# A change to a kernel

A Trainium2 kernel in raw Bass for eight cores. Each change is traced through the code before it is run; then its result is given, and at the end why.

## The inputs

From the reference program:

~~~python
kernel_name = 'mk_recurrent_d1_jaxref_2048_3e6a37'
~~~

The reference program's inputs, by name, type and shape, before any split over the cores:

~~~text
L0_attn_x: float32 [8, 2048, 2048]
L0_attn_Wq: float32 [2048, 4096]
L0_attn_Wk: float32 [2048, 1024]
L0_attn_Wv: float32 [2048, 512]
L0_attn_Wo: float32 [2048, 2048]
L0_attn_lq1: float32 [16, 128]
L0_attn_lq2: float32 [16, 128]
L0_attn_lk1: float32 [16, 128]
L0_attn_lk2: float32 [16, 128]
L0_attn_rms_w: float32 [128]
L0_ffn_w_up: float32 [4096, 2048]
L0_ffn_w_down: float32 [2048, 4096]
~~~

## The kernel

This version passes the check below. Parts that the changes do not touch are left out, as marked.

~~~python
import itertools
import numpy as np
import ml_dtypes
import concourse.bass as bass
import concourse.mybir as mybir
from concourse.bass_utils import run_bass_kernel_spmd
from concourse.alu_op_type import AluOpType as AO
from contextlib import ExitStack
F32 = mybir.dt.float32
BF16 = mybir.dt.bfloat16
I8 = mybir.dt.int8
W8 = mybir.dt.float8e4
AF = mybir.ActivationFunctionType
AX = mybir.AxisListType.X
T = 2048
E = 2048
H = 16
KVH = 4
NEG = -1e34
LAM = 0.8 - 0.6 * float(np.exp(-0.3 * 0))
CR = 1.0 - LAM
IFF = 4096
NE = E // 128
# ... lines 24 to 30 stand in the diff
    ang = th[:, None] * np.arange(T, dtype=np.float64)[None, :]
    cos, sin = np.cos(ang), np.sin(ang)
    tri = np.where(np.arange(128)[None, :] > np.arange(128)[:, None],
                   NEG, 0.0).astype(ml_dtypes.bfloat16)
    ii, jj = np.meshgrid(np.arange(128), np.arange(128), indexing="ij")
    v = (ii & jj).astype(np.int64)
    par = np.zeros((128, 128), dtype=np.int64)
    while v.max() > 0:
        par ^= (v & 1)
        v >>= 1
    h128 = np.where(par == 0, 1.0, -1.0)
    return {"cos": cos.astype(np.float32), "sin": sin.astype(np.float32), "tri": tri,
            "h128b": h128.astype(ml_dtypes.bfloat16),
            "nh128b": (-h128).astype(ml_dtypes.bfloat16),
# ... lines 45 to 60 left out
        self.sem, self.n = sem, 0
# ... lines 62 to 65 left out
def build_program():
    nc = bass.Bass("TRN2", target_bir_lowering=False)
    dt = lambda n, sh, ty, kind: nc.dram_tensor(n, sh, ty, kind=kind).ap()
    x = dt("x", [T, E], F32, "ExternalInput")
# ... lines 70 to 76 left out
    cosd = dt("cosd", [128, T], F32, "ExternalInput")
    sind = dt("sind", [128, T], F32, "ExternalInput")
# ... lines 79 to 89 left out
    out = dt("out", [T, E], F32, "ExternalOutput")
    xq_h = dt("xq_h", [128, NE * T], BF16, "Internal")
    qk_h = dt("qk_h", [20, 128, 2, T], BF16, "Internal")
    xnT_h = dt("xnT_h", [128, NE * T], BF16, "Internal")
    attT_h = dt("attT_h", [128, H * T], BF16, "Internal")
    s_h = dt("s_h", [T, E], BF16, "Internal")
    wu8_h = dt("wu8_h", [128, 32, 16, 128], W8, "Internal")
    wd8_h = dt("wd8_h", [128, 4, 32, 512], W8, "Internal")
    with ExitStack() as st:
        sbuf = lambda n, sh, ty: st.enter_context(nc.sbuf_tensor(n, sh, ty))
        sem = lambda n: st.enter_context(nc.semaphore(n))
# ... lines 101 to 109 left out
        tri_s = sbuf("tri_s", [128, 128], BF16)
# ... lines 111 to 113 left out
        idn_s = sbuf("idn_s", [128, 128], BF16)
# ... lines 115 to 118 left out
        epsidn_s = sbuf("epsidn_s", [128, 128], F32)
# ... lines 120 to 122 left out
        with ExitStack() as pa:
            with ExitStack() as px:
                xn = px.enter_context(nc.sbuf_tensor("xn", [128, 16, T], BF16, side="right"))
# ... lines 126 to 132 left out
def _lambda(nc, sem, dve, g):
    loaded, mul, mm, ex, sub, rep = (sem("l_" + n) for n in
                                     ("ld", "mul", "mm", "ex", "sub", "rep"))
    with ExitStack() as ph:
        sb = lambda n, sh: ph.enter_context(nc.sbuf_tensor(n, sh, F32))
        pt = lambda n: ph.enter_context(nc.psum_tensor(n, [128, 512], F32))
        l = [sb(f"lam_l{i}", [128, 16]) for i in range(4)]
        row1, row2, lamrow = sb("row1", [1, 16]), sb("row2", [1, 16]), sb("lamrow", [1, 16])
        p0, p1, p2 = pt("p0"), pt("p1"), pt("p2")
        loads = [(g["tri_s"], g["trid"]), (g["h128b_s"], g["h128bd"]),
                 (g["h128f_s"], g["h128fd"]), (g["idn_s"], g["idnd"]),
                 (g["onr"], g["ones_rd"]), (g["onc"], g["ones_cd"]),
                 (g["rms_s"], g["rmswd"]), (g["eps1_s"], g["eps1d"]),
                 (g["ones_s"], g["onesd"]), (g["epsidn_s"], g["epsidnd"]),
                 (g["idf_s"], g["idfd"]), (g["nh128b_s"], g["nh128bd"])] + list(zip(l, g["lqk"]))
        with nc.Block() as blk:
            @blk.sync
            def _(e):
# ... lines 151 to 153 left out
            def _(e):
# ... lines 155 to 157 left out
                e.wait_ge(ex, 1)
                dve(e, e.tensor_sub(lamrow[:, :], row1[:, :], row2[:, :]))
                e.tensor_scalar(lamrow[:, :], lamrow[:, :], float(LAM), -1.0, AO.add,
                                AO.mult).then_inc(sub, 1)
            @blk.tensor
            def _(e):
# ... lines 164 to 172 left out
            def _(e):
                e.wait_ge(mm, 1)
                e.activation(row1[:, :], p0[0:1, 0:16], AF.Exp)
                e.activation(row2[:, :], p1[0:1, 0:16], AF.Exp).then_inc(ex, 1)
                e.wait_ge(mm, 2)
                e.copy(out=g["neglam"][:, :], in_=p2[:, 0:16]).then_inc(rep, 1)
def _front(nc, sem, dve, xn, g):
    ld = [sem(f"n_ld{i}") for i in range(3)]
    var, sdv, ngd, xnd, tp, xe = (sem("n_" + n) for n in ("var", "sd", "ng", "xn", "tp", "xe"))
    mm, ev, bf, mxd, mt, dgd, rep, qd, cvd = (
        sem("h_" + n) for n in ("mm", "ev", "bf", "mx", "mt", "dg", "rep", "q", "cv"))
    qst = [sem(f"h_qst{i}") for i in range(2)]
    wl = [sem(f"w_ld{i}") for i in range(3)]
    red, col, wmm, rt, wrep = (sem("w_" + n) for n in ("red", "col", "mm", "rt", "rep"))
# ... lines 187 to 189 left out
    with ExitStack() as ph:
        sb = lambda n, sh, ty=F32: ph.enter_context(nc.sbuf_tensor(n, sh, ty))
        two = lambda n, sh, ty=F32: [sb(f"{n}{i}", sh, ty) for i in range(2)]
        pt = lambda n, sh, ty=F32: ph.enter_context(nc.psum_tensor(n, sh, ty))
        xt = [sb(f"xt{i}", [128, 2048]) for i in range(3)]
        bst, mv, sd, rstd, negmr = (two(n, [128, k]) for n, k in
                                    (("bst", 24), ("mv", 2), ("sd", 1), ("rstd", 1), ("negmr", 1)))
# ... lines 197 to 199 left out
        diag = mx
# ... lines 201 to 205 left out
        psT = [pt(f"psNT{i}", [128, 8, 128], BF16) for i in range(2)]
        psH = [pt(f"psNH{i}", [128, 512]) for i in range(4)]
        psX, psR = pt("psNX", [128, 512]), pt("psNR", [128, 512])
        with nc.Block() as blk:
            @blk.gpsimd
            def _(e):
# ... lines 212 to 218 left out
            def _(e):
# ... lines 220 to 239 left out
            def _(e):
                def turn(c):
                    for t in range(4 * c, 4 * c + 4):
                        e.wait_ge(xnd, t + 1)
                        for i in range(2):
                            n = 2 * t + i
                            if n >= 2:
                                e.wait_ge(xe, n - 1)
                            for j in range(8):
                                op = e.transpose(psT[n % 2][:, j, :],
                                                 xnb[t % 2][:, (8 * i + j) * 128:(8 * i + j + 1) * 128],
                                                 g["idn_s"][:, :])
                            op.then_inc(tp, 1)
# ... lines 253 to 264 left out
                def scale(c):
# ... lines 266 to 273 left out
                    e.matmul(psR[:, :], g["ones_s"][:, :], diag[:, :], start=True,
                             stop=True).then_inc(rep, 1)
                turn(0)
                turn(1)
                for c in range(4):
                    hadamard(c)
                    if c + 2 < 4:
                        turn(c + 2)
                    scale(c)
                for k in range(2):
                    e.wait_ge(col, k + 1)
# ... lines 285 to 294 left out
            def _(e):
                def evacuate(t):
                    for i in range(2):
                        e.wait_ge(tp, 2 * t + i + 1)
                        e.copy(out=xn[:, 8 * i:8 * i + 8, t * 128:(t + 1) * 128],
                               in_=psT[i][:, :, :]).then_inc(xe, 1)
                def normalise(c):
                    for t in range(4 * c, 4 * c + 4):
                        p = t % 2
                        e.wait_ge(var, t + 1)
                        e.activation(sd[p][:, :], mv[p][:, 1:2], AF.Sqrt,
                                     bias=g["eps1_s"][:, :]).then_inc(sdv, 1)
                        e.wait_ge(ngd, t + 1)
                        if t >= 2:
                            e.wait_ge(tp, 2 * (t - 1))
                        e.activation(xnb[p][:, :], xt[t % 3][:, :], AF.Identity,
                                     bias=negmr[p][:, :], scale=rstd[p][:, :]).then_inc(xnd, 1)
                        if t % 4:
                            evacuate(t - 1)
                    evacuate(4 * c + 3)
                def half(c):
# ... lines 316 to 330 left out
                half(0)
                for c in range(4):
                    if c + 2 < 4:
                        normalise(c + 2)
                    if c + 1 < 4:
                        half(c + 1)
                    widen(c)
                for k, src in enumerate((psH[2], psH[3], psX)):
# ... lines 339 to 341 left out
            def _(e):
                jobs = iter(range(64))
                def magnitudes(n):
                    for j in itertools.islice(jobs, n):
# ... lines 346 to 348 left out
                def statistics(c):
                    for t in range(4 * c, 4 * c + 5):
# ... lines 351 to 360 left out
                        if t > 4 * c:
# ... lines 362 to 365 left out
                            dve(e, e.reciprocal(rstd[p][:, :], sd[p][:, :]))
                            e.scalar_tensor_tensor(negmr[p][:, :], mv[p][:, 0:1], -1.0, rstd[p][:, :],
                                                   AO.mult, AO.mult).then_inc(ngd, 1)
                            magnitudes(2)
                def last_stage(c):
                    Wc = W[c % 2]
                    for k in range(8):
# ... lines 373 to 377 left out
                        op = e.tensor_tensor(Wc[:, k, :], Wc[:, k, :], psH[n % 4][:, :], AO.add)
# ... lines 379 to 387 left out
                def quantise(c):
# ... lines 389 to 396 left out
                    for i in range(4):
                        op = e.tensor_scalar(diag[:, i * 128:(i + 1) * 128], g["idf_s"][:, :],
                                             rm1[:, i:i + 1], 127.0, AO.mult, AO.mult)
# ... lines 400 to 404 left out
                    for q in range(4):
                        op = e.tensor_tensor(qi[:, 4 * q:4 * q + 4, :], W[c % 2][:, 4 * q:4 * q + 4, :],
                                             psR[:, :].unsqueeze(1).broadcast_to([128, 4, 512]), AO.mult)
# ... lines 408 to 418 left out
                for k in range(2):
                    e.reduce_sum(cols[k][:, :], acc[:, 32 * k:32 * k + 32], axis=AX).then_inc(col, 1)
                for k in range(2):
                    e.wait_ge(wmm, k + 1)
                    dve(e, e.tensor_scalar(ws[k][:, :], psH[k][0:1, 0:1], 1.0 / NW_ELEM, 1e-5,
                                           AO.mult, AO.max))
# ... lines 425 to 429 left out
def _project(nc, sem, dve, xn, vg, g):
    pj, fa, fb, rope, vm, ve, vl, tab, td, tc8 = (
        sem("p_" + n) for n in ("pj", "fa", "fb", "rope", "vm", "ve", "vl", "tab", "td", "tc"))
    ul, tl, ts = ([sem(f"p_{n}{i}") for i in range(4)] for n in ("ul", "tl", "ts"))
    st, xst = [sem(f"p_st{i}") for i in range(2)], sem("p_xst")
    qk_h, wqk, wv, xnT_h = g["qk_h"], g["wqk"], g["wv"], g["xnT_h"]
    rws, wu8, wd8 = (g["rwsu"], g["rwsd"]), g["wu8_h"], g["wd8_h"]
    with ExitStack() as ph:
        sb = lambda n, sh, ty=F32: ph.enter_context(nc.sbuf_tensor(n, sh, ty))
        wu = [sb(f"wu{i}", [128, 16, 256], BF16) for i in range(4)]
        wvs = sb("wvs", [128, 16, 512], BF16)
        cosT, sinT = sb("cosT", [128, T]), sb("sinT", [128, T])
        r1, r2, r3, r4 = ([sb(f"r{k}{i}", [128, 512]) for i in range(2)] for k in range(1, 5))
        qk = [sb(f"qk{i}", [128, 2, T], BF16) for i in range(2)]
# ... lines 444 to 446 left out
        pt = lambda n: ph.enter_context(nc.psum_tensor(n, [128, 512], F32))
        psP = [[pt(f"psP{i}{k}") for k in range(2)] for i in range(3)]
        psV = [pt(f"psV{i}") for i in range(2)]
        UNITS = [5 * gr + i for gr in range(KVH) for i in range(5) if i == 0 or 4 * gr + i - 1 < H1]
        NU, NP, NJ = len(UNITS), 4 * len(UNITS), 128
        SLOTS = [("p", p) for p in range(8)] + [("v", i) for i in range(8)] + \
            [("p", p) for p in range(8, NP)]
        def due(j):
            return 1 + j * (len(SLOTS) - 3) // NJ
# ... lines 456 to 463 left out
        with nc.Block() as blk:
            @blk.sync
            def _(e):
# ... lines 467 to 479 left out
                for j in range(NJ):
                    if j in (16, 32, 48, 64):
                        c = slice(4 * (j // 16 - 1), 4 * (j // 16))
                        e.dma_start(out=xnT_h.rearrange("p (f t) -> p f t", f=16)[:, c, :],
# ... lines 484 to 493 left out
            def _(e):
                def load(u):
                    if u >= 4:
                        e.wait_ge(pj, 8 * (u - 3))
                    for q in range(4):
                        e.dma_start(out=wu[u % 4][:, 4 * q:4 * q + 4, :],
# ... lines 500 to 515 left out
            def _(e):
                def project(p):
                    u, c = p // 4, p % 4
                    if c == 0:
                        e.wait_ge(ul[u % 4], 64 * (u // 4 + 1))
                    for part, free in enumerate((fa, fb)):
                        if p >= 3:
                            e.wait_ge(free, p - 2)
                        for k in range(16):
                            op = e.matmul(psP[p % 3][part][:, :], wu[u % 4][:, k, part * 128:(part + 1) * 128],
                                          xn[:, k, c * 512:(c + 1) * 512], start=(k == 0), stop=(k == 15))
                        op.then_inc(pj, 1)
# ... lines 528 to 536 left out
                for kind, i in SLOTS:
                    if kind == "p":
                        project(i)
# ... lines 540 to 543 left out
            def _(e):
                def ternary(j):
# ... lines 546 to 548 left out
                    e.activation(w8i[j % 4][:, :], w32[j % 4][:, :], AF.Copy,
                                 scale=rws[j // 64][:, :]).then_inc(td, 1)
                j = 0
                for s, (kind, i) in enumerate(SLOTS):
# ... lines 553 to 556 left out
                    while j < NJ and due(j) <= s:
# ... lines 558 to 560 left out
            def _(e):
                def rotate(p):
                    u, c, b = p // 4, p % 4, p % 2
                    (A, B), sl = psP[p % 3], slice(c * 512, (c + 1) * 512)
                    e.wait_ge(pj, 2 * p + 1)
                    e.tensor_tensor(r1[b][:, :], A[:, :], cosT[:, sl], AO.mult)
                    e.tensor_tensor(r3[b][:, :], A[:, :], sinT[:, sl], AO.mult).then_inc(fa, 1)
                    e.wait_ge(pj, 2 * p + 2)
                    e.tensor_tensor(r2[b][:, :], B[:, :], sinT[:, sl], AO.mult)
                    e.tensor_tensor(r4[b][:, :], B[:, :], cosT[:, sl], AO.mult).then_inc(fb, 1)
                    if c == 0 and u >= 2:
                        e.wait_ge(st[u % 2], 16 * (u // 2))
                    e.wait_ge(fb, p + 1)
                    e.tensor_tensor(qk[u % 2][:, 0, sl], r1[b][:, :], r2[b][:, :], AO.subtract)
                    e.tensor_tensor(qk[u % 2][:, 1, sl], r3[b][:, :], r4[b][:, :], AO.add).then_inc(rope, 1)
                def clip(j):
# ... lines 577 to 579 left out
                    to, src = w8t[j % 4][:, :], w8i[j % 4][:, :]
                    if j < 64:
                        to = to.rearrange("p (o k c) -> p k o c", o=2, k=4)
                        src = src.rearrange("p (k o c) -> p k o c", k=4, o=2)
                    e.tensor_scalar(to, src, 1.0, -1.0, AO.min, AO.max, saturate=False).then_inc(tc8, 1)
                e.wait_ge(tab, 32)
                j = 0
                for s, (kind, i) in enumerate(SLOTS):
                    if kind == "p":
                        if i >= 2:
                            e.wait_ge(rope, i - 1)
                        rotate(i)
                    while j < NJ and due(j) <= s - 1:
                        clip(j)
                        j += 1
# ... lines 595 to 623 stand in the diff
        cs = [sb(f"cs{i}", [128, 2, 512]) for i in range(2)]
# ... lines 625 to 633 stand in the diff
            pieces.append([(b, min(8, qt + 1 - b)) for b in range(0, qt + 1, 8)])
            first.append(first[-1] + len(pieces[t]))
# ... lines 636 to 648 stand in the diff
                    if h % 4 == 0:
                        if h >= 8:
                            e.wait_ge(en[1], first[16 * (h - 4)])
                        unit(kg[h // 4 % 2], 5 * (h // 4), kvl[h // 4 % 2])
                    if h >= 2:
                        e.wait_ge(en[1], first[16 * (h - 1)])
                    if h >= H1:
                        for i in range(2):
                            e.wait_ge(sd[i], 16 * 2 * (h - H1 + 1))
                    unit(qh[h % 2], row(h), ql[h % 2])
                def tables(p):
                    c = p % 4
                    if p >= 2:
                        e.wait_ge(rope, p - 1)
                    for k, src in enumerate((cosd, sind)):
                        e.dma_start(out=cs[p % 2][:, k, :],
                                    in_=src[:, c * 512:(c + 1) * 512]).then_inc(cl[p % 2], 16)
                def store(p):
                    e.wait_ge(rope, p + 1)
                    c = p % 4
                    e.dma_start(out=qk_h[row(H1 + p // 4)][:, :, c * 512:(c + 1) * 512],
                                in_=qs[p % 2][:, :, :]).then_inc(sd[p % 2], 16)
                def tokens(p):
                    if p >= 2:
                        e.wait_ge(pj, 2 * (p - 1))
                    for q in range(4):
                        e.dma_start(out=xa[p % 2][:, 4 * q:4 * q + 4, :],
                                    in_=xnT_h.rearrange("p (f t) -> p f t", f=16)[
                                        :, 4 * q:4 * q + 4, p % 4 * 512:p % 4 * 512 + 512]
                                    ).then_inc(xl[p % 2], 16)
                head(0)
                for p in range(2):
                    tokens(p)
                    tables(p)
# ... lines 683 to 689 stand in the diff
                        tokens(p + 2)
                    store(p)
                    if p + 2 < NP:
                        tables(p + 2)
                for h in range(h, 16):
                    head(h)
            @blk.tensor
            def _(e):
                def project(p, part, k):
# ... lines 699 to 795 stand in the diff
                    ks, r = (t % 16 + 1) * 128, t % 4
# ... lines 797 to 835 stand in the diff
                        e.wait_ge(sd[p % 2], 16 * (p // 2))
                    dve(e, e.tensor_tensor(qs[p % 2][:, 0, :], r1[:, :], r2[:, :], AO.subtract))
                    e.tensor_tensor(r1[:, :], B[:, :], cos, AO.mult).then_inc(fb, 1)
                    e.wait_ge(fb, p + 1)
                    e.tensor_tensor(qs[p % 2][:, 1, :], r3[:, :], r1[:, :], AO.add).then_inc(rope, 1)
# ... lines 841 to 847 stand in the diff
                    if len(pieces[t]) == 2:
                        dve(e, e.tensor_add(Zs[:, two], z, Za[:, four + 2:four + 4]))
                        z = Zs[:, two]
                    dve(e, e.reciprocal(R[:, two], z))
                    dve(e, e.scalar_tensor_tensor(cf[:, one], R[:, 2 * r + 1:2 * r + 2],
                                                  g["neglam"][:, h:h + 1], z[:, 0:1],
                                                  AO.mult, AO.mult))
                    dve(e, e.tensor_scalar(e1[:, 0:ks], e1[:, 0:ks], cf[:, one], None, AO.mult))
                    e.wait_ge(dg, t + 1)
                    e.tensor_add(e0[:, 0:ks], e0[:, 0:ks], e1[:, 0:ks]).then_inc(dif, 1)
                def evacuate(t):
                    m, q = t // 4, t % 4
                    for i, (b, nb) in enumerate(pieces[t]):
                        n = first[t] + i
                        e.wait_ge(tp, n + 1)
# ... lines 863 to 869 stand in the diff
                        e.wait_ge(sqd, m)
                        e.wait_ge(atd, m)
                    e.tensor_copy(araw[:, :], psAt[:, :]).then_inc(ar, 1)
                def normed(m):
                    e.wait_ge(rsd, m + 1)
                    e.wait_ge(ar, m + 1)
                    if m >= 2:
                        e.wait_ge(ast[m % 2], 16 * (m // 2))
# ... lines 878 to 895 stand in the diff
                    if i >= 3:
                        e.wait_ge(pj, 8 * (i - 2))
                    for q in range(4):
                        e.dma_start(out=wu[i % 3][:, 4 * q:4 * q + 4, :],
                                    in_=wqk[row(H1 + i), :, 4 * q:4 * q + 4, :]).then_inc(ul[i % 3], 16)
                def diagonal(t):
                    qt = t % 16
# ... lines 903 to 921 stand in the diff
                                in_=att[m % 2][:, :]).then_inc(ast[m % 2], 16)
                for i in range(3):
                    unit_load(i)
# ... lines 925 to 938 stand in the diff
    mm, ev = sem("o_mm"), sem("o_ev")
    wl, al = ([sem(f"o_{n}{i}") for i in range(4)] for n in ("wl", "al"))
    sto = [sem(f"o_st{i}") for i in range(4)]
    wo, s_h, attT_h = g["wo"], g["s_h"], g["attT_h"]
    with ExitStack() as ph:
        sb = lambda n, sh: ph.enter_context(nc.sbuf_tensor(n, sh, BF16))
        wos = [sb(f"wos{i}", [128, 16, 512]) for i in range(4)]
        atc = [sb(f"atc{i}", [128, 16, 512]) for i in range(4)]
        sstg = [sb(f"sstg{i}", [128, 512]) for i in range(4)]
        psS = [ph.enter_context(nc.psum_tensor(f"psS{i}", [128, 512], F32)) for i in range(4)]
        with nc.Block() as blk:
            @blk.gpsimd
            def _(e):
# ... lines 952 to 957 left out
            def _(e):
# ... lines 959 to 972 left out
            def _(e):
# ... lines 974 to 979 left out
            def _(e):
# ... lines 981 to 992 left out
def _ffn(nc, sem, dve, g):
    xl, rl, sq, mm, hm, ev, qd, cv = (sem("f_" + n) for n in
                                      ("xl", "rl", "sq", "mm", "hm", "ev", "q", "cv"))
    mxd, mt, dgd, rep, bet = (sem("f_" + n) for n in ("mx", "mt", "dg", "rep", "bet"))
# ... lines 997 to 1002 left out
    with ExitStack() as ph:
        sb = lambda n, sh, ty=F32: ph.enter_context(nc.sbuf_tensor(n, sh, ty))
        pt = lambda n, sh, ty=F32: ph.enter_context(nc.psum_tensor(n, sh, ty))
# ... lines 1006 to 1013 left out
        mx, diag = sb("fmx", [128, 512]), sb("fdiag", [128, 512])
# ... lines 1015 to 1020 left out
        psU = [pt(f"psU{i}", [128, 512]) for i in range(2)]
        psH = [pt(f"psHf{i}", [128, 512]) for i in range(2)]
        psD = [pt(f"psD{i}", [128, 512]) for i in range(4)]
# ... lines 1024 to 1035 left out
        with nc.Block() as blk:
            @blk.sync
            def _(e):
# ... lines 1039 to 1043 left out
                def up_first(c):
                    if c:
                        e.wait_ge(mm, NG * c)
                    for q in range(4):
                        e.dma_start(out=xq[:, 4 * q:4 * q + 4, :],
                                    in_=xq_h.rearrange("p (f t) -> p f t", f=16)[
                                        :, 4 * q:4 * q + 4, c * 512:(c + 1) * 512]).then_inc(xl, 16)
# ... lines 1051 to 1105 left out
            def _(e):
# ... lines 1107 to 1115 left out
                def up(c):
                    e.wait_ge(xl, 64 * (c + 1))
                    for o in range(NG):
# ... lines 1119 to 1132 left out
                        elif o:
# ... lines 1134 to 1142 left out
                def spread_scale(c):
                    e.wait_ge(dgd, c + 1)
                    e.wait_ge(ev, NG * (c + 1))
                    e.matmul(psR[c][:, :], g["ones_s"][:, :], diag[:, :], start=True,
# ... lines 1147 to 1175 left out
            def _(e):
# ... lines 1177 to 1188 left out
                def up(c):
                    for o in range(NG):
# ... lines 1191 to 1208 left out
                        first = 18 if c == 1 else 1
                        if c and first <= o < first + 8:
                            if c == 1 and o == first:
                                e.wait_ge(hm, NG + 16)
                            convert(c - 1, o - first)
                    leave(NG * c + NG - 1)
                def gate(c):
                    for m in range(16 * c, 16 * c + 16):
# ... lines 1217 to 1222 left out
                        e.activation(gb[m % 2][:, :], psD[i][:, :], AF.Silu,
                                     scale=beta[c % 2][:, i:i + 1]).then_inc(sg, 1)
# ... lines 1225 to 1232 left out
            def _(e):
                def inner(r, by):
                    a, t = W[:, 4 * r:4 * r + 4, :], W[:, 4 * by:4 * by + 4, :]
                    pa_, pt_ = (v.rearrange("p (i two) c -> p i two c", two=2) for v in (a, t))
                    e.tensor_tensor(pt_[:, :, 0, :], pa_[:, :, 0, :], pa_[:, :, 1, :], AO.add)
                    dve(e, e.tensor_tensor(pt_[:, :, 1, :], pa_[:, :, 0, :], pa_[:, :, 1, :],
                                           AO.subtract))
                    e.tensor_tensor(a[:, 0:2, :], t[:, 0:2, :], t[:, 2:4, :], AO.add)
                    dve(e, e.tensor_tensor(a[:, 2:4, :], t[:, 0:2, :], t[:, 2:4, :], AO.subtract))
                def outer(i, j, k, l):
                    a, b, p, m = (W[:, 4 * q:4 * q + 4, :] for q in (i, j, k, l))
                    e.tensor_tensor(p, a, b, AO.add)
                    dve(e, e.tensor_tensor(m, a, b, AO.subtract))
                reg = [W[:, 4 * q:4 * q + 4, :] for q in where]
                for c in range(4):
# ... lines 1248 to 1265 left out
                    dve(e, e.tensor_scalar(thr, thr, g["rwsu"][:, :], None, AO.mult))
                    dve(e, e.scalar_tensor_tensor(thr, thr, 64e-5 * 127.0 ** 2 * 2048.0, thr,
                                                  AO.mult, AO.mult))
# ... lines 1269 to 1278 left out
                    for i in range(4):
                        op = e.tensor_scalar(diag[:, i * 128:(i + 1) * 128], g["idf_s"][:, :],
                                             rm2[:, i:i + 1], 127.0, AO.mult, AO.mult)
# ... lines 1282 to 1285 left out
                    dve(e, e.tensor_tensor(bt, m1, m1, AO.mult))
                    dve(e, e.tensor_tensor(bt, bt, m2[:, :], AO.mult))
                    e.tensor_scalar(bt, bt, g["combo_s"][:, :], None, AO.mult).then_inc(bet, 1)
# ... lines 1289 to 1291 left out
                    for r in turns:
                        e.tensor_tensor(K2i[:, 4 * r:4 * r + 4, :], reg[r],
                                        psR[c][:, :].unsqueeze(1).broadcast_to([128, 4, 512]),
                                        AO.mult).then_inc(qd, 1)
            @blk.gpsimd
            def _(e):
                for m in range(64):
# ... lines 1299 to 1302 left out
                    e.tensor_tensor(gb[m % 2][:, :], gb[m % 2][:, :], sx[:, i, :],
                                    AO.mult).then_inc(pm, 1)
                    e.wait_ge(pm, m + 1)
                    e.tensor_tensor(xo[j % 2][:, i, :], gb[m % 2][:, :], xo[j % 2][:, i, :],
                                    AO.add).then_inc(pa, 1)
def _prep_inputs(L0_attn_x, L0_attn_Wq, L0_attn_Wk, L0_attn_Wv, L0_attn_Wo,
# ... lines 1309 to 1316 left out
    wupT = np.ascontiguousarray(np.asarray(L0_ffn_w_up, dtype=f32).T)
    wdnT = np.ascontiguousarray(np.asarray(L0_ffn_w_down, dtype=f32).T)
    base = {
        "wqk": wqk, "wv": wv, "wo": wo, "wupT": wupT, "wdnT": wdnT,
        "lq1": np.ascontiguousarray(np.asarray(L0_attn_lq1, dtype=f32).T),
        "lq2": np.ascontiguousarray(np.asarray(L0_attn_lq2, dtype=f32).T),
        "lk1": np.ascontiguousarray(np.asarray(L0_attn_lk1, dtype=f32).T),
        "lk2": np.ascontiguousarray(np.asarray(L0_attn_lk2, dtype=f32).T),
# ... lines 1325 to 1348 left out
~~~

## The check

Each version is built for the chip and then run in the instruction-level simulator with its race detector on. The run must end, and the outputs must be finite and agree with the reference within bounds. A version can fail by a data race, a semaphore race, a deadlock, NaN or inf, wrong values, a read of memory that it has not written, or a refusal by the build. The simulator fills memory that was never written with NaN and refuses most reads of bytes that still belong to an earlier tile.

## Change 1, to the kernel above

~~~diff
--- before.py
+++ after.py
@@ -24,7 +24,7 @@
 NF2 = IFF // 128
 NW_ELEM = float(E * IFF)
 C0 = 1.0 / (127.0 ** 3 * 2048.0 * 64.0)
-H1 = 8
+H1 = 10
 ISQ = float(1.0 / np.sqrt(128.0))
 def _host_consts():
     th = 10000.0 ** (-np.arange(128, dtype=np.float64) / 128.0)
@@ -595,29 +595,29 @@
                 for j in range(j, NJ):
                     clip(j)
 def _attention(nc, sem, dve, pool, vg, g):
+    kvl, ql = ([sem(f"a_{n}{i}") for i in range(2)] for n in ("kvl", "ql"))
     en, ex = ([sem(f"a_{n}{c}") for c in range(2)] for n in ("en", "ex"))
-    dg, dif, ysd, tp, tv = (sem("a_" + n) for n in ("dg", "dif", "ysd", "tp", "tv"))
+    dg, dif, ysd, dzd, tp, tv = (sem("a_" + n) for n in ("dg", "dif", "ysd", "dzd", "tp", "tv"))
     av, ar, sqd, ss, lnd, rsd, atd = (sem("a_" + n) for n in
                                       ("av", "ar", "sq", "ss", "ln", "rs", "at"))
     pj, fa, fb, rope = (sem("q_" + n) for n in ("pj", "fa", "fb", "rope"))
-    cl, sd, xl, ast, kvl, ql = ([sem(f"q_{n}{i}") for i in range(2)]
-                                for n in ("cl", "sd", "xl", "ast", "kvl", "ql"))
+    cl, sd, xl, ast = ([sem(f"q_{n}{i}") for i in range(2)] for n in ("cl", "sd", "xl", "ast"))
     ul = [sem(f"q_ul{i}") for i in range(3)]
     qk_h, attT_h, wqk, cosd, sind = (g[n] for n in ("qk_h", "attT_h", "wqk", "cosd", "sind"))
-    xnT_h = g["xnT_h"]
-    tri_s, idn_s = g["tri_s"], g["idn_s"]
-    NT, NM, SK, NP, PACE = 256, 64, 2, 4 * (16 - H1), 6 if H1 <= 8 else 8
+    xnT_h, tri_s, idn_s = g["xnT_h"], g["tri_s"], g["idn_s"]
+    NT, NM, SK, NP = 256, 64, 2, 4 * (16 - H1)
     with ExitStack() as ph:
         sb = lambda n, sh, ty=F32: ph.enter_context(nc.sbuf_tensor(n, sh, ty))
         pt = lambda n, sh, ty=F32: ph.enter_context(nc.psum_tensor(n, sh, ty))
-        kg = [sb(f"kg{i}", [128, 2, T], BF16) for i in range(2)]
-        qh = [sb(f"qh{i}", [128, 2, T], BF16) for i in range(2)]
-        eb = [[sb(f"eb{c}{i}", [128, T], BF16) for i in range(4 - 2 * c)] for c in range(2)]
+        kg = [sb(f"kg{i}", [128, 2 * T], BF16) for i in range(2)]
+        qh = [sb(f"qh{i}", [128, 2 * T], BF16) for i in range(2)]
+        eb = [[sb(f"eb{c}{i}", [128, T], BF16) for i in range(4 - c)] for c in range(2)]
         P = [sb(f"P{i}", [128, T], BF16) for i in range(2)]
         PT = [sb("PT0", [128, 12, 512], BF16), sb("PT1", [128, 16, 512], BF16)]
-        Za, Zs, R, cf, Z2, zz = (sb(n, [128, k]) for n, k in
-                                 (("Za", 16), ("Zs", 8), ("R", 8), ("cf", 4), ("Z2", 16), ("zz", 4)))
-        araw, sqb, dz, rsb = (sb(n, [128, 512]) for n in ("araw", "sqb", "dz", "rsb"))
+        Za, Zs, R, cf, Z2 = sb("Za", [128, 16]), sb("Zs", [128, 8]), sb("R", [128, 8]), \
+            sb("cf", [128, 4]), sb("Z2", [128, 4])
+        dz = [sb(f"dz{i}", [128, 512]) for i in range(2)]
+        araw, sqb, lnb, rsb = (sb(n, [128, 512]) for n in ("araw", "sqb", "lnb", "rsb"))
         att = [sb(f"att{i}", [128, 512], BF16) for i in range(2)]
         xa = [sb(f"xa{i}", [128, 16, 512], BF16) for i in range(2)]
         wu = [sb(f"wa{i}", [128, 16, 256], BF16) for i in range(3)]
@@ -625,9 +625,9 @@
         r1, r2, r3 = (sb(n, [128, 512]) for n in ("ra", "rb", "rc"))
         qs = [sb(f"qs{i}", [128, 2, 512], BF16) for i in range(2)]
         psE = [pt(f"psE{c}", [128, 1024]) for c in range(2)]
-        psT, psAt = pt("psPT", [128, 8, 128], BF16), pt("psAt", [128, 512])
-        psP = [pt(f"psQ{i}", [128, 512]) for i in range(2)]
-        psSS = psAt
+        psT = [pt(f"psPT{i}", [128, 8, 128], BF16) for i in range(2)]
+        psAt, psP = pt("psAt", [128, 512]), pt("psQ", [128, 512])
+        psSS = psP
         pieces, first = [], [0]
         for t in range(NT):
             qt = t % 16
@@ -636,13 +636,13 @@
         def row(h):
             return 5 * (h // 4) + h % 4 + 1
         def due(s):
-            return min(32 * NP, 32 * s // PACE)
+            return min(32 * NP, max(0, 16 * ((s - 3) // 4) + min(16, 8 * ((s - 3) % 4))))
         with nc.Block() as blk:
             @blk.sync
             def _(e):
                 def unit(to, u, landed):
                     for half in range(2):
-                        e.dma_start(out=to[64 * half:64 * half + 64, :, :],
+                        e.dma_start(out=to[64 * half:64 * half + 64, :].rearrange("r (c t) -> r c t", c=2),
                                     in_=qk_h[u].rearrange("(c r) f t -> f r c t", c=2)[half]
                                     ).then_inc(landed, 16)
                 def head(h):
@@ -683,7 +683,7 @@
                 head(1)
                 h = 2
                 for p in range(NP):
-                    while h < 16 and 16 * (h - 1) <= PACE * (p + 1):
+                    while h < 16 and 16 * (h - 1) <= 8 * p + 9:
                         head(h)
                         h += 1
                     if p + 2 < NP:
@@ -699,97 +699,112 @@
                     if k == 0 and part == 0:
                         e.wait_ge(ul[p // 4 % 3], 64 * (p // 12 + 1))
                         e.wait_ge(xl[p % 2], 64 * (p // 2 + 1))
-                    if k == 0 and p:
-                        e.wait_ge((fa, fb)[part], p)
-                    op = e.matmul(psP[part][:, :], wu[p // 4 % 3][:, k, part * 128:(part + 1) * 128],
+                    if k == 0 and part == 1:
+                        e.wait_ge(fa, p + 1)
+                    elif k == 0 and p:
+                        e.wait_ge(fb, p)
+                    if k == 0 and 2 * p + part >= 2:
+                        e.wait_ge(lnd, 2 * p + part - 1)
+                    op = e.matmul(psP[:, :], wu[p // 4 % 3][:, k, part * 128:(part + 1) * 128],
                                   xa[p % 2][:, k, :], start=(k == 0), stop=(k == 15))
                     if k == 15:
                         op.then_inc(pj, 1)
-                done = [0]
-                def fill(upto):
-                    for n in range(done[0], upto):
-                        project(n // 32, n % 32 // 16, n % 16)
-                    done[0] = max(done[0], upto)
-                def energies(t, i):
+                def energies(t, beside, share):
                     h, qt = t // 16, t % 16
                     kp, qp = kg[(h // 4) % 2], qh[h % 2]
-                    if qt == 0 and i == 0:
+                    if qt == 0:
                         e.wait_ge(ql[h % 2], 32 * (h // 2 + 1))
-                        if h % 4 == 0:
-                            e.wait_ge(kvl[h // 4 % 2], 32 * (h // 8 + 1))
-                    b, nb = pieces[t][i]
-                    n = first[t] + i
-                    for c in range(2):
-                        if n:
-                            e.wait_ge(ex[c], n)
-                        for b4 in range(0, nb, 4):
-                            k = min(4, nb - b4)
-                            diag = b + b4 + k == qt + 1
-                            op = e.matmul(psE[c][:, b4 * 128:(b4 + k) * 128],
-                                          qp[:, c, qt * 128:(qt + 1) * 128],
-                                          kp[:, c, (b + b4) * 128:(b + b4 + k) * 128],
-                                          start=True, stop=not diag)
-                            if diag:
-                                op = e.matmul(psE[c][:, (b4 + k - 1) * 128:(b4 + k) * 128],
-                                              idn_s[:, :], tri_s[:, :], start=False, stop=True)
-                        op.then_inc(en[c], 1)
+                    if t % 64 == 0:
+                        e.wait_ge(kvl[(h // 4) % 2], 32 * (h // 8 + 1))
+                    for i, (b, nb) in enumerate(pieces[t]):
+                        n = first[t] + i
+                        for c in range(2):
+                            if n:
+                                e.wait_ge(ex[c], n)
+                            for b4 in range(0, nb, 4):
+                                k = min(4, nb - b4)
+                                col = c * T + (b + b4) * 128
+                                diag = b + b4 + k == qt + 1
+                                op = e.matmul(psE[c][:, b4 * 128:(b4 + k) * 128],
+                                              qp[:, c * T + qt * 128:c * T + (qt + 1) * 128],
+                                              kp[:, col:col + k * 128], start=True, stop=not diag)
+                                if diag:
+                                    op = e.matmul(psE[c][:, (b4 + k - 1) * 128:(b4 + k) * 128],
+                                                  idn_s[:, :], tri_s[:, :], start=False, stop=True)
+                            op.then_inc(en[c], 1)
+                            for _ in itertools.islice(beside, share):
+                                pass
                 def turn(t, i):
                     b, nb = pieces[t][i]
                     n = first[t] + i
                     e.wait_ge(ysd, t + 1)
-                    if n:
-                        e.wait_ge(tv, n)
+                    if n >= 2:
+                        e.wait_ge(tv, n - 1)
                     for j in range(nb):
-                        op = e.transpose(psT[:, j, :], P[t % 2][:, (b + j) * 128:(b + j + 1) * 128],
+                        op = e.transpose(psT[n % 2][:, j, :], P[t % 2][:, (b + j) * 128:(b + j + 1) * 128],
                                          idn_s[:, :])
-                    op.then_inc(tp, 1)
+                        if j == nb - 1:
+                            op.then_inc(tp, 1)
+                        if j % 2:
+                            yield
                 def values(m, part):
                     gr, nk = m // 16, 4 * (m % 4) + 4
+                    lo, hi = nk * part // 2, nk * (part + 1) // 2
                     if part == 0:
                         e.wait_ge(tv, first[4 * m + 4])
                         if m:
-                            e.wait_ge(lnd, m)
-                    for kt in range(nk * part // 2, nk * (part + 1) // 2):
+                            e.wait_ge(ar, m)
+                    for kt in range(lo, hi):
                         q0 = max(0, kt - (nk - 4)) * 128
                         op = e.matmul(psAt[:, q0:512], vg[:, kt, gr * 128:(gr + 1) * 128],
                                       PT[m % 2][:, kt, q0:512], start=(kt == 0), stop=(kt == nk - 1))
-                    if part:
-                        op.then_inc(av, 1)
+                        if kt == nk - 1:
+                            op.then_inc(av, 1)
+                        yield
                 def sumsq(m):
                     e.wait_ge(sqd, m + 1)
+                    if m + 3 <= 2 * NP:
+                        e.wait_ge((fa, fb)[m % 2], (m + 2) // 2 + 1)
+                    elif m:
+                        e.wait_ge(lnd, m)
                     e.matmul(psSS[:, :], g["ones_s"][:, :], sqb[:, :], start=True,
                              stop=True).then_inc(ss, 1)
-                energies(0, 0)
-                for s in range(NT + 12):
-                    m, part = divmod(s - 10, 4)
-                    if part == 0 and 0 <= m < NM:
-                        sumsq(m)
-                    if s + 1 < NT:
-                        energies(s + 1, 0)
+                def work(s):
                     if 3 <= s < NT + 3:
-                        turn(s - 3, 0)
-                    fill((due(s) + due(s + 1)) // 2)
-                    if s + 1 < NT and len(pieces[s + 1]) > 1:
-                        energies(s + 1, 1)
-                    if 3 <= s < NT + 3 and len(pieces[s - 3]) > 1:
-                        turn(s - 3, 1)
+                        yield from turn(s - 3, 0)
                     m, part = divmod(s - 7, 4)
                     if 0 <= m < NM and part < 2:
-                        values(m, part)
-                    fill(due(s + 1))
+                        yield from values(m, part)
+                    if 3 <= s < NT + 3 and len(pieces[s - 3]) > 1:
+                        yield from turn(s - 3, 1)
+                    for n in range(due(s), due(s + 1)):
+                        project(n // 32, n % 32 // 16, n % 16)
+                        yield
+                    if 0 <= m < NM and part == 3:
+                        sumsq(m)
+                        yield
+                def amount(s):
+                    m, part = divmod(s - 7, 4)
+                    return due(s + 1) - due(s) + (4 * (s % 16) + 4) // 8 + \
+                        (2 * (m % 4) + 2 if 0 <= m < NM and part < 2 else 0)
+                energies(0, iter(()), 0)
+                for s in range(NT + 12):
+                    beside = work(s)
+                    if s + 1 < NT:
+                        energies(s + 1, beside, amount(s) // (2 * len(pieces[s + 1])) + 1)
+                    for _ in beside:
+                        pass
             @blk.scalar
             def _(e):
                 def first_exp(t):
                     if t >= 4:
                         e.wait_ge(ysd, t - 3)
-                    if t >= 2:
-                        e.wait_ge(dif, t - 1)
                     for i, (b, nb) in enumerate(pieces[t]):
                         n = first[t] + i
                         for c in range(2):
                             e.wait_ge(en[c], n + 1)
                             a = (t % 4) * 4 + 2 * i + c
-                            e.activation(eb[c][t % (4 - 2 * c)][:, b * 128:(b + nb) * 128],
+                            e.activation(eb[c][t % (4 - c)][:, b * 128:(b + nb) * 128],
                                          psE[c][:, 0:nb * 128], AF.Exp, scale=ISQ,
                                          accum_out=Za[:, a:a + 1]).then_inc(ex[c], 1)
                 def second_exp(t):
@@ -797,39 +812,42 @@
                     e.wait_ge(dif, t + 1)
                     if t >= 2:
                         e.wait_ge(tp, first[t - 1])
-                    if t >= 16:
-                        e.wait_ge(sqd, t // 4 - 3)
+                    if t >= 4:
+                        e.wait_ge(dzd, t - 3)
                     e.activation(P[t % 2][:, 0:ks], eb[0][t % 4][:, 0:ks], AF.Exp,
                                  scale=R[:, 2 * r:2 * r + 1],
-                                 accum_out=Z2[:, t % 16:t % 16 + 1]).then_inc(ysd, 1)
+                                 accum_out=Z2[:, r:r + 1]).then_inc(ysd, 1)
                 def inv_rms(m):
                     e.wait_ge(ss, m + 1)
                     if m:
+                        e.wait_ge(rsd, m)
+                    e.activation(lnb[:, :], psSS[:, :], AF.Ln,
+                                 scale=1.0 / (128.0 * CR * CR)).then_inc(lnd, 1)
+                    if m:
                         e.wait_ge(atd, m)
-                        e.wait_ge(rsd, m)
-                    e.activation(rsb[:, :], psSS[:, :], AF.Ln,
-                                 scale=1.0 / (128.0 * CR * CR)).then_inc(lnd, 1)
                     e.wait_ge(lnd, m + 1)
-                    e.activation(rsb[:, :], rsb[:, :], AF.Exp, scale=-0.5).then_inc(rsd, 1)
+                    e.activation(rsb[:, :], lnb[:, :], AF.Exp,
+                                 scale=-0.5).then_inc(rsd, 1)
                 for s in range(NT + 12):
                     if s < NT:
                         first_exp(s)
                     if s >= SK and s - SK < NT:
                         second_exp(s - SK)
-                    m, part = divmod(s - 10, 4)
+                    m, part = divmod(s - 11, 4)
                     if part == 0 and 0 <= m < NM:
                         inv_rms(m)
             @blk.vector
             def _(e):
-                def rotate(p):
-                    A, B = psP
-                    cos, sin = (cs[p % 2][:, k, :] for k in range(2))
+                def rotate_even(p):
+                    A, (cos, sin) = psP, (cs[p % 2][:, k, :] for k in range(2))
                     e.wait_ge(cl[p % 2], 32 * (p // 2 + 1))
                     e.wait_ge(pj, 2 * p + 1)
                     if p:
                         e.wait_ge(rope, p)
                     e.tensor_tensor(r1[:, :], A[:, :], cos, AO.mult)
                     e.tensor_tensor(r3[:, :], A[:, :], sin, AO.mult).then_inc(fa, 1)
+                def rotate_odd(p):
+                    B, (cos, sin) = psP, (cs[p % 2][:, k, :] for k in range(2))
                     e.wait_ge(pj, 2 * p + 2)
                     dve(e, e.tensor_tensor(r2[:, :], B[:, :], sin, AO.mult))
                     if p >= 2:
@@ -841,7 +859,7 @@
                 def combine(t):
                     h, ks, r = t // 16, (t % 16 + 1) * 128, t % 4
                     one, two, four = slice(r, r + 1), slice(2 * r, 2 * r + 2), 4 * r
-                    e0, e1 = eb[0][t % 4], eb[1][t % 2]
+                    e0, e1 = eb[0][t % 4], eb[1][t % 3]
                     e.wait_ge(ex[0], first[t + 1])
                     e.wait_ge(ex[1], first[t + 1])
                     z = Za[:, four:four + 2]
@@ -863,7 +881,7 @@
                         if m >= 2:
                             e.wait_ge(av, m - 1)
                         e.tensor_copy(PT[m % 2][:, b:b + nb, q * 128:(q + 1) * 128],
-                                      psT[:, 0:nb, :]).then_inc(tv, 1)
+                                      psT[n % 2][:, 0:nb, :]).then_inc(tv, 1)
                 def raw(m):
                     e.wait_ge(av, m + 1)
                     if m:
@@ -878,18 +896,20 @@
                     e.scalar_tensor_tensor(att[m % 2][:, :], araw[:, :], g["rms_s"][:, :], rsb[:, :],
                                            AO.mult, AO.mult).then_inc(atd, 1)
                 for s in range(NT + 14):
+                    if s >= 3 and s - 3 < NT:
+                        evacuate(s - 3)
                     m, part = divmod(s - 9, 4)
                     if part == 0 and 0 <= m < NM:
                         raw(m)
-                    if 3 <= s < NT + 3:
-                        evacuate(s - 3)
-                    m, part = divmod(s - 11, 4)
+                    m, part = divmod(s - 12, 4)
                     if part == 0 and 0 <= m < NM:
                         normed(m)
                     if s < NT:
                         combine(s)
-                    if s % PACE == PACE - 1 and s // PACE < NP:
-                        rotate(s // PACE)
+                    if s >= 4 and s % 8 == 4 and s // 8 < NP:
+                        rotate_even(s // 8)
+                    if s >= 8 and s % 8 == 0 and s // 8 <= NP:
+                        rotate_odd(s // 8 - 1)
             @blk.gpsimd
             def _(e):
                 def unit_load(i):
@@ -903,19 +923,21 @@
                     e.wait_ge(ex[0], first[t + 1])
                     d = eb[0][t % 4][:, qt * 128:(qt + 1) * 128]
                     e.tensor_tensor(d, d, tri_s[:, :], AO.add).then_inc(dg, 1)
+                def eps_diagonal(t):
+                    m, q, r = t // 4, t % 4, t % 4
+                    e.wait_ge(ysd, t + 1)
+                    if m >= 2:
+                        e.wait_ge(sqd, m - 1)
+                    e.tensor_scalar(dz[m % 2][:, q * 128:(q + 1) * 128], g["epsidn_s"][:, :],
+                                    Z2[:, r:r + 1], Z2[:, r:r + 1],
+                                    AO.mult, AO.mult).then_inc(dzd, 1)
                 def squares(m):
-                    z = Z2[:, 4 * (m % 4):4 * (m % 4) + 4]
-                    e.wait_ge(ysd, 4 * m + 4)
-                    pool(e, e.tensor_tensor(zz[:, :], z, z, AO.mult))
                     e.wait_ge(ar, m + 1)
                     if m:
                         e.wait_ge(ss, m)
                     pool(e, e.tensor_tensor(sqb[:, :], araw[:, :], araw[:, :], AO.mult))
-                    for i in range(4):
-                        op = e.tensor_scalar(dz[:, i * 128:(i + 1) * 128], g["epsidn_s"][:, :],
-                                             zz[:, i:i + 1], None, AO.mult)
-                    pool(e, op)
-                    e.tensor_tensor(sqb[:, :], sqb[:, :], dz[:, :], AO.add).then_inc(sqd, 1)
+                    e.wait_ge(dzd, 4 * m + 4)
+                    e.tensor_tensor(sqb[:, :], sqb[:, :], dz[m % 2][:, :], AO.add).then_inc(sqd, 1)
                 def save_att(m):
                     e.wait_ge(atd, m + 1)
                     e.dma_start(out=attT_h[:, m * 512:(m + 1) * 512],
@@ -925,14 +947,16 @@
                 for s in range(NT + 14):
                     if s < NT:
                         diagonal(s)
+                    if s >= SK + 1 and s - SK - 1 < NT:
+                        eps_diagonal(s - SK - 1)
                     m, part = divmod(s - 9, 4)
                     if part == 0 and 0 <= m < NM:
                         squares(m)
-                    m, part = divmod(s - 12, 4)
+                    m, part = divmod(s - 13, 4)
                     if part == 0 and 0 <= m < NM:
                         save_att(m)
-                    if s and s % (4 * PACE) == 0 and s // (4 * PACE) + 2 < 16 - H1:
-                        unit_load(s // (4 * PACE) + 2)
+                    if s and s % 32 == 0 and s // 32 + 2 < 16 - H1:
+                        unit_load(s // 32 + 2)
                 for i in range(2):
                     e.wait_ge(ast[i], 16 * 32)
 def _wo(nc, sem, g):
~~~

### Trace

1. The hunks, in order.
 - `H1` goes 8 → 10, which changes `UNITS`, `NP` and `row(H1 + i)`.
 - Attention setup: new semaphore `dzd`, and `NP = 4 * (16 - H1)` = 24. `kg`/`qh` are flattened, `eb[1]` gets 3 tiles and `dz` gets 2. `lnb` is new, `zz` goes, and `Z2` shrinks to 4 columns.
 - PSUM: `psT` becomes two tiles, `psP` one tile, and `psSS = psP`.
 - `due`, the `unit` view and the `head` pace change.
 - Tensor queue: `project`, `energies`, `turn`, `values` and `sumsq` are rewritten, with generator `work(s)`.
 - Scalar queue: `first_exp` loses its `dif` wait, `second_exp` waits `dzd`, and `inv_rms` uses `lnb` at offset 11.
 - Vector queue: `rotate` splits into even and odd, `e1` is indexed by `t % 3`, and `evacuate` goes first.
 - GpSimd queue: `eps_diagonal`, `squares`, `save_att` at offset 13, `unit_load` every 32 steps.

2. Space. Attention tiles in bytes per partition:
 - `kg` 16384, `qh` 16384, `eb` 7·4096 = 28672, `P` 8192, `PT` 28672.
 - small tiles 160, `dz` 4096, the four fp32 rows 8192, `att` 2048.
 - `xa` 32768, `wu` 24576, `cs` 8192, `ra/rb/rc` 6144, `qs` 4096.
 
 The sum is 188576. With `vg` at 16·512·2 = 16384 (its allocation is left out), that is 204960. The 128-wide constants add about 3.6 KB, some shapes unseen, giving roughly 208600 of about 212800. It fits on what is printed. PSUM holds `psE` 4 banks, `psT` 2, `psAt` 1 and `psP` 1, which is exactly the 8 banks the Trainium skill gives.

3. `H1 = 10` in `_project`: `UNITS` has 4 key units and 10 query units, so `NP` there is 56 and `SLOTS` has 64 entries. `due(127)` = 1 + 127·61//128 = 61, inside the list. In `head`, h = 10 is issued when 16·9 = 144 ≤ 8p + 9, so p = 17, after stores 0..16. Its wait `16 * 2 * (h - H1 + 1)` = 32 per `sd[i]` needs stores 0..3. Consistent.

4. Does the removed `dif` wait in `first_exp` let `eb[1][t % 3]` be overwritten early? The last reader is `combine(t-3)`, signalled by `dif` ≥ t−2. The scalar queue ran `second_exp(t-3)` at step t−1, and that waits `dif` ≥ t−2. ScalarE is strict FIFO, so the wait has passed. Closed. `eb[0][t % 4]` is covered by `e.wait_ge(ysd, t - 3)`.

5. `Z2[:, r]` is rewritten by `second_exp(t)` after `dzd` ≥ t−3, meaning `eps_diagonal(t-4)` has read it. `dz[m % 2]` is rewritten after `sqd` ≥ m−1, meaning `squares(m-2)` is done. `squares` waits `dzd` ≥ 4m+4 before reading `dz`. `turn` n writes `psT[n % 2]` after `tv` ≥ n−1, so the copy of n−2 is out. All ordered.

6. The single bank `psP` is now shared by projection halves and sums of squares. Number the halves g = 2p + part. `due` gives: due(3) = 0, due(4) = 8, due(5) = due(6) = due(7) = 16, due(8) = 24, due(9) = due(10) = due(11) = 32, due(12) = 40, due(13) = 48. `work(s)` projects `range(due(s), due(s + 1))`, so half 0 is issued at steps 3 and 4, half 1 at 7 and 8, and half 2 at 11 and 12.

7. `sumsq(m)` is issued where `divmod(s - 7, 4)` has part 3, so s = 4m + 10. `sumsq(0)` is at step 10, after half 1 and before half 2. The final `for _ in beside` exhausts each step's generator, so nothing slides between steps in the wrong order.

8. What does `sumsq(0)` wait for? `e.wait_ge(sqd, 1)`, then `m + 3 <= 2 * NP` is 3 ≤ 48, so `e.wait_ge((fa, fb)[m % 2], (m + 2) // 2 + 1)` is `wait_ge(fa, 2)`. The half before it in the bank is half 1, whose evacuation is `fb` ≥ 1. Is the `fa` count of 2 reachable here?

9. `fa` rises by one per `rotate_even(p)`: `e.tensor_tensor(r3[:, :], A[:, :], sin, AO.mult).then_inc(fa, 1)`. `rotate_even(0)` takes it to 1. `rotate_even(1)`, at vector step 12, first runs `e.wait_ge(pj, 2 * p + 1)`, which is `pj` ≥ 3. `pj` rises only at `k == 15` of a half, so 3 means half 2 has finished. No other printed line of the phase increments `q_fa` or `q_pj`.

10. Half 2 is on the same tensor queue as `sumsq(0)`, behind its wait. PE may pull weight loads ahead, but the Trainium skill's TensorE page keeps matmuls in program order. Half 2 also carries `e.wait_ge(lnd, 2 * p + part - 1)`, here `lnd` ≥ 1. That comes from `inv_rms(0)`, which waits `ss` ≥ 1, the increment of `sumsq(0)` itself. The cycle closes twice: `sumsq(0)` → `fa` 2 → half 2 → `sumsq(0)`, and half 2 → `lnd` 1 → `ss` 1 → `sumsq(0)`.

11. Is it only the first trip? For m = 1 the wait is `fb` ≥ 2, which is half 3, while half 3 is issued at steps 15 and 16 and `sumsq(1)` at step 14. For m = 45 it is `fb` ≥ 24, half 47, issued at 191 and 192 against step 190. The wait always names half m+2, one later than the half m+1 just written.

12. Does another fault precede step 10? Half 1 waits `fa` ≥ 1, supplied at vector step 4 from half 0, and `rotate_odd(0)` at step 8 waits `pj` ≥ 2, supplied by half 1. The qk load views keep 64 rows with c split as 2·T, matching the flattened `kp`/`qp` columns `c * T + ...`. `eps_diagonal` takes SBUF operands only, so GpSimd's bar on PSUM does not touch it. `values(0)` is at steps 7 and 8, behind `tv` ≥ first[4], supplied by turns up to step 6. `raw(0)` waits `av` ≥ 1, `squares(0)` waits `ar` ≥ 1 and `dzd` ≥ 4, all earlier in the pipeline. So `sqd` reaches 1 and the tensor queue arrives at the `fa` wait.

13. Weighing: the buffer rotations, PSUM count and removed waits close. The `sumsq` wait is unreachable on every schedule, at the first token group of the first head. The forecast is that the tensor queue stops before `sumsq(0)` with `fa` at 1, the other engines run dry behind it, and the run ends as a deadlock.

Verdict before the run: it deadlocks (chance of passing: 3 in 100).

### Result

The version deadlocked.

~~~text
DeadlockException: Deadlock detected!
simulate(): machine quiescent with 5 timeline(s) still parked — deadlock:
  Core 0: PE waits for DVE, DVE waits for PE.
  Core 0: PE is stuck at I-6765 (EventSemaphore, just before kernel.py:770): q_fa (Sem183) is 1 and must be >= 2. DVE I-17342 (TensorTensor, kernel.py:848) would add 1, but comes 43 instructions after I-17299, where DVE is stuck; 22 more instructions would add to it.
  Core 0: DVE is stuck at I-17299 (EventSemaphore, just before kernel.py:883): a_tp (Sem173) is 8 and must be >= 9. PE I-6782 (Matmult, kernel.py:744) would add 1, but comes 17 instructions after I-6765, where PE is stuck; 375 more instructions would add to it.
  Core 0: PL is stuck at I-22016 (EventSemaphore, just before kernel.py:925): a_ex0 (Sem167) is 16 and must be >= 18. ACT I-14075 (Activation, kernel.py:807) would add 1, but comes 12 instructions after I-14063, where ACT is stuck; 367 more instructions would add to it.
  Core 0: SP is stuck at I-6295 (EventSemaphore, just before kernel.py:645): a_en1 (Sem166) is 15 and must be >= 24. PE I-6769 (Matmult, kernel.py:732) would add 1, but comes 4 instructions after I-6765, where PE is stuck; 368 more instructions would add to it.
  Core 0: ACT is stuck at I-14063 (EventSemaphore, just before kernel.py:807): a_en1 (Sem166) is 15 and must be >= 16. PE I-6769 (Matmult, kernel.py:732) would add 1, but comes 4 instructions after I-6765, where PE is stuck; 368 more instructions would add to it.
~~~

## Trying a fix

Steps 8 to 11 found it: PE's `q_fa` is 1 and must be >= 2 because `sumsq(0)` names half m+2. It should name half m+1, so `fb` >= 1 here; the guard must reach m = 46, whose half 47 it otherwise skips.

~~~diff
--- before.py
+++ after.py
@@ -764,6 +764,6 @@
                 def sumsq(m):
                     e.wait_ge(sqd, m + 1)
-                    if m + 3 <= 2 * NP:
-                        e.wait_ge((fa, fb)[m % 2], (m + 2) // 2 + 1)
+                    if m + 2 <= 2 * NP:
+                        e.wait_ge((fa, fb)[(m + 1) % 2], (m + 1) // 2 + 1)
                     elif m:
                         e.wait_ge(lnd, m)
~~~

Half g ends in tensor step 4g + 4, its evacuation sits in vector step 4g + 4, and `sumsq(g - 1)` follows in tensor step 4g + 6, so the new wait is always reachable. Half m+1 already waited for `lnd` >= m, which covers the previous sum. No tile or semaphore is added. What remains is a race or wrong value that the early deadlock hid; the recounted rotations show none, so a pass is likely. Chance of passing: 86 in 100.

The patched version passed the check.

The run confirms that the corrected index and guard end the deadlock, and that no race or wrong value hid behind it in the simulator; the patched version was not run on a chip. The patch cures the fault. The wait names just the evacuation that the bank needs, so it gives up no overlap and no part of the change. The try says that the guard must reach m = 46, which is too strong. `rotate_odd(23)` at vector step 192 waits for `fb` >= 24 before `raw(46)` at step 193, `squares(46)` waits for the `ar` of `raw(46)`, and `sumsq(46)` waits for `sqd` >= 47. So the evacuation of half 47 is ordered before `sumsq(46)` even without the wider guard, which only states it directly. The guard's reach to m = 46 was not tested apart from the index.

## Why change 1 failed

A queue cannot pass a wait whose increment depends on its own later instructions; the rule comes from the code. In a shared bank, a write that overwrites what was written there last has to be ordered after the evacuation of that result, and cannot wait for the evacuation of a half that the same queue has still to issue. Before the change `psSS` was `psAt`, so sums of squares and projection halves shared no bank. A chip would be harmed too (not run): the Trainium skill's page on debugging hangs lists unsatisfiable semaphore waits as a cause.

The trace in hindsight. Steps 8 to 10 decided it. Step 8 holds, and the cycle that steps 9 and 10 find is real, but each has a detail to correct. Step 10's "The cycle closes twice" undercounts: a third closure runs through `tp`, because `evacuate(8)` at vector step 11 waits for `turn(8, 0)`, which stands in tensor step 11. That is where the message shows DVE, so `rotate_even(1)` at step 12 was never reached. Step 9 says that `rotate_even(1)` first runs the `pj` wait; the wait on `cl[p % 2]` stands before it, which does not change the cycle. Step 2 takes the shape of `vg` and some constants from left-out lines, and says so; the build went through, so space is settled. The orderings closed in steps 4 and 5 are tested beyond the stop only by the patched version, which keeps those lines.

To carry over. When an unrelated matmul is slotted into a PSUM bank shared with a projection, compute for its first and last trips which half its wait names and at which step the same queue issues that half. The wait can be met only if that half is already issued, and the write must be ordered, by this wait or another, after the evacuation of the latest one issued.
